# A change to a kernel

A Trainium2 kernel in raw Bass. Each change is traced through the code before it is run; then its result is given, and at the end why.

## The inputs

From the reference program:

~~~python
kernel_name = 'mk_seq_postln_d2_jaxref_r8_4a166e'
~~~

The reference program's inputs, by name, type and shape:

~~~text
L0_attn_hidden: float32 [4, 1024, 128]
L0_attn_norm1_w: float32 [128]
L0_attn_norm2_w: float32 [128]
L0_attn_g_wq: float32 [128, 128]
L0_attn_g_kv_down: float32 [128, 32]
L0_attn_g_k_up: float32 [32, 32]
L0_attn_g_v_up: float32 [32, 32]
L0_attn_g_wo: float32 [128, 128]
L0_attn_l_wq: float32 [128, 128]
L0_attn_l_wk: float32 [128, 32]
L0_attn_l_wv: float32 [128, 32]
L0_attn_l_wo: float32 [128, 128]
L0_ffn_Wg: float32 [128, 8]
L0_ffn_bg: float32 [8]
L0_ffn_W1: float32 [8, 128, 512]
L0_ffn_b1: float32 [8, 512]
L0_ffn_W2: float32 [8, 512, 128]
L0_ffn_b2: float32 [8, 128]
L1_attn_W_q: float32 [128, 64]
L1_attn_W_k: float32 [128, 64]
L1_attn_W_v: float32 [128, 64]
L1_attn_W_o: float32 [64, 128]
L1_ffn_wqkv: float32 [2, 128, 1536]
L1_ffn_q_scale: float32 [2, 64]
L1_ffn_k_scale: float32 [2, 64]
L1_ffn_wo: float32 [2, 512, 128]
L1_ffn_ln_g: float32 [2, 128]
L1_ffn_ln_b: float32 [2, 128]
L1_ffn_w1: float32 [2, 128, 682]
L1_ffn_b1: float32 [2, 682]
L1_ffn_w2: float32 [2, 341, 128]
L1_ffn_b2: float32 [2, 128]
~~~

## The kernel

This version passes the check below. Parts that the changes do not touch are left out, as marked.

~~~python
import numpy as np
import concourse.bass as bass
from concourse import mybir
from concourse.alu_op_type import AluOpType as ALU
from contextlib import ExitStack
ACT = mybir.ActivationFunctionType
AX = mybir.AxisListType.X
F32, F16, BF16, I32 = mybir.dt.float32, mybir.dt.float16, mybir.dt.bfloat16, mybir.dt.int32
B, S, D = 4, 1024, 128
NT = S // 128
H, KV, HD = 16, 4, 8
GQ = H // KV
# ... lines 13 to 18 left out
NH, DH, W2 = 8, 64, 64
INNER = NH * DH
DEPTH = 2
# ... lines 22 to 25 left out
def constant_tables():
# ... lines 27 to 32 left out
    kk = np.arange(64)[None, :]
# ... lines 34 to 60 left out
    sg = np.concatenate([-ss[:, :DH // 2], ss[:, DH // 2:]], 1)
# ... lines 62 to 68 left out
    def add(self, kind, *key):
        k = self.next[kind] % self.size[kind]
        self.next[kind] += 1
        n = self.used.get((kind, k), 0)
        self.used[(kind, k)] = n + 1
        assert key not in self.at, key
        self.at[key] = (kind, k, n)
# ... lines 76 to 81 left out
def plan():
# ... lines 83 to 111 left out
    for i in range(2 * E + 1):
        if i < 2 * E:
            t.add("D", "h", i, 0)
            t.add("D", "h", i, 1)
        if i > 0:
            t.add("H", "eo", i - 1)
    t.add("D", "GT")
    t.add("D", "b2")
    t.add("D", "toT", 3)
    for n in ("lq", "lk", "lkv", "lv"):
        t.add("D", n)
    t.add("H", "lM")
    for n in ("ls", "lo", "loT", "lwo"):
# ... lines 125 to 142 stand in the diff
            for c in range(len(CH)):
                t.add("D", "fw1", l, hb, c)
            t.add("H", "fw2", l, hb)
    return t
def build(nc, A):
    tk = plan()
    ctx = ExitStack()
    with ctx:
        def sb(name, shape, dt=F32):
            return ctx.enter_context(nc.sbuf_tensor(name, shape, dt))
        ident = sb("ident", [128, 128])
# ... lines 154 to 173 left out
        wo = sb("wo", [128, DEPTH, 4, 128])
# ... lines 175 to 177 left out
        xpos = sb("xpos", [128, DEPTH, NT, 2, 2, DH])
        X = sb("X", [128, NT, 128])
        R = sb("R", [128, NT, 128])
# ... lines 181 to 185 left out
        st_m = sb("st_m", [128, 160])
        st_i = sb("st_i", [128, 160], I32)
        st_y = sb("st_y", [128, 160])
# ... lines 189 to 196 left out
        def carve(shape, dt=F32):
            n = int(np.prod(shape[1:]))
            size = {F32: 4, F16: 2}[dt]
            words = (n * size + 31) // 32 * 8
            v = arena[0:shape[0], cursor[0]:cursor[0] + words]
            if dt is F16:
                v = v.bitcast(F16)
            v = v[:, 0:n]
            cursor[0] += words
            assert cursor[0] * 4 <= arena_bytes, cursor[0] * 4
            names = "abcde"[:len(shape) - 1]
            if len(shape) > 2:
                v = v.rearrange(f"p ({' '.join(names)}) -> p {' '.join(names)}", **{c: s for c, s in zip(names[1:], shape[2:])})
            return v
# ... lines 211 to 218 left out
        OT = carve([128, KV, 512])
# ... lines 220 to 225 left out
        hbuf = [carve([128, HC, 512]) for _ in range(3)]
        GT = carve([E, S])
        cursor[0] = 0
        lqT, lkT, lvT, lz, lqz = (carve([HL, S]) for _ in range(5))
        lm = [carve([128, S]) for _ in range(3)]
        lone = carve([HL, S])
        lkt = carve([128, NT, HL])
        lvt = carve([128, NT, HL])
        lM = carve([HL, NT, HL])
        lA = carve([128, NT, 128])
# ... lines 236 to 242 stand in the diff
        fqT = [carve([128, 4, 128]) for _ in range(2)]
        fkT = [carve([128, 4, 192]) for _ in range(2)]
        V = [carve([128, INNER]) for _ in range(5)]
        Vsh = [carve([128, INNER]) for _ in range(5)]
        fP = [carve([128, NH, 128]) for _ in range(2)]
# ... lines 248 to 257 stand in the diff
        frd = sb("frd", [128, 2, NH])
        PD = [ctx.enter_context(nc.psum_tensor(f"PD{i}", [128, 1024], F32)) for i in range(3)]
        PH = [ctx.enter_context(nc.psum_tensor(f"PH{i}", [128, 512], F32)) for i in range(2)]
        sems = {}
        def sg(name):
            if name not in sems:
                sems[name] = ctx.enter_context(nc.semaphore("s_" + name))
            return sems[name]
        def slot(*key):
            kind, k, n = tk.at[key]
            return (PD if kind == "D" else PH)[k]
        def fill(pe, *key):
            kind, k, n = tk.at[key]
            if n:
                pe.wait_ge(sg(f"free_{kind}{k}"), n)
            return (PD if kind == "D" else PH)[k][:, :]
        def filled(*key):
            kind, k, n = tk.at[key]
            return sg(f"full_{kind}{k}")
        def read(eng, *key):
            kind, k, n = tk.at[key]
            eng.wait_ge(sg(f"full_{kind}{k}"), n + 1)
            return (PD if kind == "D" else PH)[k][:, :]
        def freed(*key):
            kind, k, n = tk.at[key]
            return sg(f"free_{kind}{k}")
# ... lines 284 to 340 left out
        with nc.Block() as block:
            @block.sync
            def _(sp):
                for dst, src in loads:
                    sp.dma_start(dst, src).then_inc(sg("weights"), 16)
            @block.gpsimd
            def _(pool):
# ... lines 348 to 351 left out
            def _(dve):
# ... lines 353 to 381 left out
            def _(pe):
                pe.wait_ge(sg("weights"), 16 * len(loads))
                pe.transpose(PH[0][0:LAT, 0:128], raw["g_kv_down"], ident[:, :]).then_inc(sg("w_down"), 1)
# ... lines 385 to 393 left out
        with nc.Fori(0, B) as b:
            with nc.Block() as block:
                @block.sync
                def _(sp):
                    src = x_in[bass.ds(b, 1)].rearrange("b (T u w q) d -> (b u) q T w d", T=4, u=4, w=2)
# ... lines 399 to 401 left out
                    for u in range(4):
                        for T in range(4):
                            sp.dma_start(Xv[32 * u:32 * u + 32, T], src[u, :, T]).then_inc(sg("x_in"), 16)
# ... lines 405 to 417 left out
                    for u in range(4):
                        for T in range(4):
                            sp.dma_start(dst[u, :, T], Nv[32 * u:32 * u + 32, T]).then_inc(sg("x_out"), 16)
                    sp.wait_ge(sg("x_out"), 256)
                @block.tensor
                def _(pe):
# ... lines 424 to 426 left out
                    def to_t(i, src, place):
                        pe.wait_ge(sg("src"), i + 1)
# ... lines 429 to 431 left out
                        ins.then_inc(filled("toT", i), 1)
# ... lines 433 to 437 left out
                    for a in range(2):
# ... lines 439 to 441 left out
                        for i in range(2):
# ... lines 443 to 446 left out
                            ins.then_inc(filled("qkv", a, i), 1)
                        if a == 1:
# ... lines 449 to 454 left out
                            ins.then_inc(filled("vwin"), 1)
                        pe.wait_ge(sg("split"), a + 1)
                        for i in range(2):
                            p = fill(pe, "qT", a, i).bitcast(F16).rearrange("p (j n) -> p j n", j=2)
                            for j in range(2):
                                for t in range(NT):
                                    src = Qs[:, t, 2 * i + j].rearrange("p s n -> p (s n)")
                                    ins = pe.transpose(p[:, j, 128 * t:128 * t + 128], src, ident16[:, :])
                            ins.then_inc(filled("qT", a, i), 1)
                        for i in range(2):
                            p = fill(pe, "kT", a, i).bitcast(F16).rearrange("p (j n) -> p j n", j=2)
                            for j in range(2):
                                for t in range(NT):
                                    src = Kpad[:, t, 2 * i + j].rearrange("p s g d -> p (s g d)")
                                    ins = pe.transpose(p[:, j, 128 * t:128 * t + 128], src, ident16[:, :])
                            ins.then_inc(filled("kT", a, i), 1)
# ... lines 471 to 473 left out
                        for half in range(2):
                            if a == 0:
                                units = attention_units(0, half)
                                ready = []
                                def values(g, kc, first):
# ... lines 479 to 491 left out
                                    if kc == kcs - 1:
                                        ins.then_inc(filled("O", 0, half, g), 1)
                                lag = None
                                for (g, kc, jp) in units:
# ... lines 496 to 508 left out
                                    ins.then_inc(filled("S", 0, half, g, kc, jp), 1)
# ... lines 510 to 515 left out
                                for i in range(2):
# ... lines 517 to 522 left out
                                    ins.then_inc(filled("Ot", 0, half, i), 1)
                            else:
                                first = nP
                                for g in range(KV):
# ... lines 527 to 537 left out
                                    ins.then_inc(filled("S", 1, half, g), 1)
# ... lines 539 to 547 left out
                                ins.then_inc(filled("O", 1, half), 1)
# ... lines 549 to 554 left out
                                ins.then_inc(filled("Ot", 1, half, 0), 1)
# ... lines 556 to 559 left out
                            ins.then_inc(filled("At", a, half), 1)
# ... lines 561 to 565 left out
                            ins.then_inc(filled("wo", a, half), 1)
# ... lines 567 to 571 left out
                    ins.then_inc(filled("gate"), 1)
                    for i in range(2 * E + 1):
                        if i < 2 * E:
                            hb, e = divmod(i, E)
                            for k in range(2):
# ... lines 577 to 581 left out
                                ins.then_inc(filled("h", i, k), 1)
                        if i > 0:
# ... lines 584 to 591 left out
                            ins.then_inc(filled("eo", i - 1), 1)
# ... lines 593 to 596 left out
                    ins.then_inc(filled("GT"), 1)
# ... lines 598 to 601 left out
                    ins.then_inc(filled("b2"), 1)
                    to_t(3, X, in_order)
                    pe.wait_ge(sg("xT"), 4)
                    def project(name, w):
# ... lines 606 to 609 left out
                        ins.then_inc(filled(name), 1)
# ... lines 611 to 616 left out
                    ins.then_inc(filled("lkv"), 1)
# ... lines 618 to 622 left out
                    ins.then_inc(filled("lM"), 1)
# ... lines 624 to 628 left out
                    ins.then_inc(filled("ls"), 1)
# ... lines 630 to 637 left out
                    ins.then_inc(filled("lo"), 1)
                    pe.wait_ge(sg("l_O"), 1)
                    p = fill(pe, "loT")
                    for t in range(NT):
                        ins = pe.transpose(by_tiles(p[0:HL, :], t), lO[:, t, :], ident[:, :])
                    ins.then_inc(filled("loT"), 1)
                    pe.wait_ge(sg("l_OT"), 1)
                    p = fill(pe, "lwo")
                    for t in range(NT):
                        ins = pe.matmul(p[:, 128 * t:128 * t + 128], lOT[:, 128 * t:128 * t + 128], lwo[:, :], start=True, stop=True)
                    ins.then_inc(filled("lwo"), 1)
# ... lines 649 to 655 stand in the diff
                                    ins = pe.matmul(p[:, 512 * k:512 * k + 512], hT[:, 128 * i:128 * i + 128],
                                                    wqkv[:, l, 512 * k:512 * k + 512], start=True, stop=True)
                                ins.then_inc(filled("fqk", l, i), 1)
# ... lines 659 to 680 stand in the diff
                                        c = 512 * (h % 2) + 128 * (h // 2)
                                        ins = pe.matmul(p[64 * w:64 * w + 64, c:c + 128],
                                                        fqT[k % 2][r:r + 64, h // 2, 64 * w:64 * w + 64],
# ... lines 684 to 694 stand in the diff
                                p = fill(pe, "fO", l, t)
                                for h in range(NH):
                                    for w in range(2):
                                        vv = (Vsh if w == 0 else V)[k % 5]
                                        ins = pe.matmul(p[64 * w:64 * w + 64, 64 * h:64 * h + 64],
# ... lines 700 to 719 stand in the diff
                        for t in range(NT):
                            ins = pe.transpose(p[:, 128 * t:128 * t + 128], hT[:, 128 * t:128 * t + 128], ident[:, :])
                        ins.then_inc(filled("toT", 6 + 4 * l), 1)
                        to_t(7 + 4 * l, N, by_tiles)
                        pe.wait_ge(sg("xT"), 5 + l)
                        for hb in range(2):
                            for c, (c0, m) in enumerate(CH):
                                p = fill(pe, "fw1", l, hb, c)
# ... lines 728 to 730 left out
                                ins.then_inc(filled("fw1", l, hb, c), 1)
                            pe.wait_ge(sg("U"), (2 * l + hb + 1) * len(CH))
# ... lines 733 to 739 left out
                            ins.then_inc(filled("fw2", l, hb), 1)
# ... lines 741 to 755 left out
                def _(act):
                    def out_xT(i, k):
                        p = read(act, "toT", i)
                        act.activation(xT[:, PAD:PAD + S], p, ACT.Copy).then_inc(freed("toT", i), 1)
# ... lines 760 to 763 left out
                    for a in range(2):
                        out_xT(a, a)
                        act.wait_ge(sg("set"), 7)
                        for i in range(2):
                            p = read(act, "qkv", a, i).rearrange("p (t n) -> p t n", t=4)
                            if a == 0:
                                act.activation(Vaug[:, 4 * i:4 * i + 4, :, 0:HD],
                                               p[:, :, 160:192].rearrange("p t (g d) -> p t g d", g=KV), ACT.Copy).then_inc(sg("V_part"), 1)
                            act.activation(QK[:, 4 * i:4 * i + 4, :], p[:, :, 0:160], ACT.Copy).then_inc(sg("qk"), 1)
# ... lines 773 to 778 left out
                        else:
                            p = read(act, "vwin").rearrange("p (u n) -> p u n", u=16)
                            for w in range(2):
                                act.activation(Vwin[64 * w:64 * w + 64, :, :, w, 0:HD],
                                               p[64 * w:64 * w + 64, :, 0:32].rearrange("p u (g d) -> p u g d", g=KV),
                                               ACT.Copy).then_inc(sg("V_part"), 1)
# ... lines 785 to 788 left out
                        for s in range(2):
                            act.activation(Qs[:, :, :, s, :], QR[:, :, 0:128].rearrange("p t (j n) -> p t j n", j=GQ),
                                           ACT.Copy).then_inc(sg("q_hi"), 1)
                        for i in range(2):
                            p = read(act, "qT", a, i).bitcast(F16).rearrange("p (j n) -> p j n", j=2)
                            act.activation(QT[:, 2 * i:2 * i + 2, :], p, ACT.Copy).then_inc(sg("QT"), 1)
                            act.wait_ge(sg("QT"), 2 * a + i + 1)
                            act.sem_inc(freed("qT", a, i), 1)
                        for half in range(2):
                            for u in attention_units(a, half):
# ... lines 799 to 806 left out
                                act.activation(pb[:, :, 0:n], p[:, :, 0:n], ACT.Exp, scale=INV_SQRT_HD).then_inc(freed("S", a, half, *u), 1)
# ... lines 808 to 811 left out
                            act.activation(AT, p, ACT.Copy).then_inc(sg("AT"), 1)
# ... lines 813 to 816 left out
                    act.activation(gtmp[1][:, :, :], gtmp[0][:, :, :], ACT.Exp).then_inc(sg("g_exp"), 1)
                    for i in range(2 * E):
# ... lines 819 to 821 left out
                        for k in range(2):
                            p = read(act, "h", i, k)
                            for c in range(2):
                                hc = 2 * k + c
                                act.activation(hbuf[i % 3][:, hc, :], p[:, 512 * c:512 * c + 512], ACT.Gelu_apprx_tanh,
                                               bias=b1[:, e, hc:hc + 1]).then_inc(sg("gelu"), 1)
# ... lines 828 to 830 left out
                    act.activation(GT, p[0:E, :], ACT.Copy).then_inc(sg("GT"), 1)
# ... lines 832 to 834 left out
                    for i in range(3):
                        act.wait_ge(sg("l_min"), i + 1)
                        if i < 2:
                            act.activation(lm[i][0:HL, :], lm[i][0:HL, :], ACT.Exp).then_inc(sg("l_exp"), 1)
                        else:
                            act.activation(lm[i][:, 0:NT * HL], lm[i][:, 0:NT * HL], ACT.Exp).then_inc(sg("l_exp"), 1)
                    p = read(act, "lv")
                    act.activation(lvT, p[0:HL, :], ACT.Copy).then_inc(sg("l_v"), 1)
# ... lines 843 to 845 left out
                    act.activation(lOT, p[0:HL, :], ACT.Copy).then_inc(sg("l_OT"), 1)
                    act.wait_ge(sg("l_OT"), 1)
                    act.sem_inc(freed("loT"), 1)
                    for l in range(DEPTH):
                        def shifted(i, k):
                            p = read(act, "toT", i)
                            act.activation(hT[0:64, :], p[0:64, :], ACT.Copy).then_inc(sg("h_part"), 1)
                            act.activation(hT[64:128, 1:S], p[64:128, 0:S - 1], ACT.Copy).then_inc(sg("h_part"), 1)
                            act.wait_ge(sg("h_part"), 2 * k)
# ... lines 855 to 872 stand in the diff
                                    read(act, "fO", (k - 5) // NT, (k - 5) % NT)
                                    act.wait_ge(sg(f"v_shift{(k - 4) % 5}"), 32 * ((k - 4) // 5 + 1))
# ... lines 875 to 915 stand in the diff
                            for c, (c0, m) in enumerate(CH):
                                p = read(act, "fw1", l, hb, c)
                                k = (2 * l + hb) * len(CH) + c
                                if k >= 2:
                                    act.wait_ge(sg("U"), k - 1)
                                act.activation(GL[k % 2][0:m, :], p[0:m, 512:1024], ACT.Gelu,
                                               bias=fb1[0:m, l, 1, c:c + 1]).then_inc(sg("GL"), 1)
                @block.vector
                def _(dve):
                    chain = [0]
                    def link(ins):
                        chain[0] += 1
                        ins.then_inc(sg("dve_chain"), 1)
                        dve.wait_ge(sg("dve_chain"), chain[0])
                    def rsqrt(n):
                        m, y, t = st_m[:, 0:n], st_y[:, 0:n], st_t[:, 0:n]
                        link(dve.tensor_scalar(st_i[:, 0:n], m.bitcast(I32), 1, None, ALU.logical_shift_right))
                        link(dve.tensor_scalar(y.bitcast(I32), st_i[:, 0:n], -1.0, 1597463007.0, ALU.mult, ALU.add))
                        for _ in range(3):
                            link(dve.tensor_tensor(t, y, y, ALU.mult))
                            link(dve.scalar_tensor_tensor(out=t, in0=t, scalar=-0.5, in1=m, op0=ALU.mult, op1=ALU.mult))
                            link(dve.scalar_tensor_tensor(out=y, in0=t, scalar=1.5, in1=y, op0=ALU.add, op1=ALU.mult))
# ... lines 938 to 950 left out
                    def signal(name):
                        dve.sem_inc(sg(name), 1)
                    dve.wait_ge(sg("x_in"), 256)
                    for a in range(2):
                        src = (X, R)[a][:, :, :]
# ... lines 956 to 1005 left out
                        for half in range(2):
                            Av = At.rearrange("p t (g j d) -> p t g j d", g=KV, j=GQ)
                            if a == 0:
                                for g in range(KV):
# ... lines 1010 to 1013 left out
                                    ov = OT[:, g, :].rearrange("p (T w u q) -> p T w u q", T=2, u=4, w=2)
# ... lines 1015 to 1046 left out
                            dve.sem_inc(freed("wo", a, half), 1)
# ... lines 1048 to 1133 left out
                    link(dve.reciprocal(st_y[:, 0:NT], st_a[:, 0:NT]))
                    link(dve.tensor_tensor(lO, p[:, :, 0:HL], per_token(HL), ALU.mult))
                    dve.sem_inc(freed("lo"), 1)
                    signal("l_O")
                    p = read(dve, "lwo").rearrange("p (t n) -> p t n", t=NT)
                    link(dve.tensor_tensor(R[:, :, :], X[:, :, :], p, ALU.add))
                    dve.sem_inc(freed("lwo"), 1)
                    layer_norm(R[:, :, :], X[:, :, :])
# ... lines 1142 to 1196 stand in the diff
                                for r in range(2):
                                    ins = dve.tensor_tensor(fO[0].rearrange("p (h r n) -> p r h n", h=4, r=2)[:, r],
                                                            p.rearrange("p (h r) n -> p r h n", r=2)[:, r],
                                                            frd[:, k % 2, 4 * r:4 * r + 4].unsqueeze(2).to_broadcast([128, 4, DH]), ALU.mult)
# ... lines 1201 to 1210 stand in the diff
                        signal("src")
                        signal("src")
                        for hb in range(2):
                            if l or hb:
                                read(dve, "fw2", l if hb else l - 1, 1 - hb)
                            link(dve.memset(U[64:96, 2, :], 1.0))
# ... lines 1217 to 1233 left out
                def _(pool):
# ... lines 1235 to 1239 left out
                    pool.wait_ge(sg("set"), 4)
                    pool.memset(Vwin[0:64, :, :, 0, HD:HD + 1], 1.0).then_inc(sg("set"), 1)
                    pool.wait_ge(sg("set"), 5)
# ... lines 1243 to 1251 stand in the diff
                    for s in sems.values():
                        sp.sem_clear(s)
_INS = ['L0_attn_hidden', 'L0_attn_norm1_w', 'L0_attn_norm2_w', 'L0_attn_g_wq', 'L0_attn_g_kv_down', 'L0_attn_g_k_up',
# ... lines 1255 to 1276 left out
~~~

## The check

Each version is built for the chip and then run in the instruction-level simulator with its race detector on. The run must end, and the outputs must be finite and agree with the reference within bounds. A version can fail by a data race, a semaphore race, a deadlock, NaN or inf, wrong values, a read of memory that it has not written, or a refusal by the build. The simulator fills memory that was never written with NaN and refuses most reads of bytes that still belong to an earlier tile.

## Change 1, to the kernel above

~~~diff
--- before.py
+++ after.py
@@ -125,18 +125,22 @@
         t.add("D", n)
     for l in range(DEPTH):
         t.add("D", "toT", 4 + 4 * l)
-        for i in range(NT):
+        for i in range(NT + 3):
+            if 0 <= i - 1 < NT:
+                t.add("D", "fT", l, i - 1)
             if i < NT:
                 t.add("D", "fqk", l, i)
                 t.add("H", "fv", l, i)
-            if i % 4 == 3:
-                for j in range(i - 3, i + 1):
-                    t.add("D", "fT", l, j)
-                    t.add("D", "fS", l, j)
-                    t.add("D", "fPT", l, j)
-                    t.add("H", "fO", l, j)
-                    t.add("H", "fOT", l, j)
-                t.add("H", "fwo", l, i // 4)
+            if 0 <= i - 3 < NT:
+                t.add("H", "fOT", l, i - 3)
+            if 0 <= i - 2 < NT:
+                t.add("D", "fPT", l, i - 2)
+            if 0 <= i - 1 < NT:
+                t.add("D", "fS", l, i - 1)
+            if 0 <= i - 2 < NT:
+                t.add("H", "fO", l, i - 2)
+            if i - 3 in (3, 7):
+                t.add("H", "fwo", l, (i - 3) // 4)
         for i in range(1, 4):
             t.add("D", "toT", 4 + 4 * l + i)
         for hb in range(2):
@@ -236,7 +240,7 @@
         lO = carve([128, NT, HL])
         lOT = carve([HL, S])
         cursor[0] = 0
-        QKs = carve([128, 4, 16, DH])
+        QKs = carve([128, 2, 16, DH])
         SQb = carve([128, 16, DH])
         T1 = [carve([128, 16, DH]) for _ in range(2)]
         T2 = carve([128, 16, DH])
@@ -248,10 +252,13 @@
         fPT = [carve([128, NH, 128]) for _ in range(1)]
         fO = [carve([128, INNER]) for _ in range(1)]
         fOT = carve([128, 4, 512])
-        U = QKs.rearrange("p a b c -> p (a b c)")[:, 0:3 * 512].rearrange("p (a b) -> p a b", a=3)
+        U = carve([128, 3, 512])
         GL = [T1[i].rearrange("p a b -> p (a b)")[:, 0:512] for i in range(2)]
-        fss = sb("fss", [128, 4, 16])
-        frn = sb("frn", [128, 4, 16])
+        fss = sb("fss", [128, 16])
+        fm = sb("fm", [128, 2, 16])
+        fi = sb("fi", [128, 16], I32)
+        fy = sb("fy", [128, 2, 16])
+        ft = sb("ft", [128, 16])
         frq = sb("frq", [128, 4, NH])
         fnm = sb("fnm", [128, 2, NH])
         fden = sb("fden", [128, 2, NH])
@@ -649,7 +656,16 @@
                     for l in range(DEPTH):
                         to_t(4 + 4 * l, X, in_order)
                         pe.wait_ge(sg("hT"), 2 * l + 1)
-                        for i in range(NT):
+                        for i in range(NT + 3):
+                            t = i - 1
+                            k = l * NT + t
+                            if 0 <= t < NT:
+                                pe.wait_ge(sg("rot"), 2 * k + 2)
+                                p = fill(pe, "fT", l, t)
+                                for h in range(8):
+                                    ins = pe.transpose(p[:, 128 * h:128 * h + 128],
+                                                       T1[k % 2].rearrange("p a b -> p (a b)")[:, 128 * h:128 * h + 128], ident[:, :])
+                                ins.then_inc(filled("fT", l, t), 1)
                             if i < NT:
                                 p = fill(pe, "fqk", l, i)
                                 for k in range(2):
@@ -659,22 +675,32 @@
                                 p = fill(pe, "fv", l, i)
                                 pe.matmul(p, hT[:, 128 * i:128 * i + 128], wqkv[:, l, 1024:1536],
                                           start=True, stop=True).then_inc(filled("fv", l, i), 1)
-                            if i % 4 != 3:
-                                continue
-                            for t in range(i - 3, i + 1):
-                                k = l * NT + t
-                                pe.wait_ge(sg("rot"), k + 1)
-                                p = fill(pe, "fT", l, t)
-                                for h in range(8):
-                                    ins = pe.transpose(p[:, 128 * h:128 * h + 128],
-                                                       T1[k % 2].rearrange("p a b -> p (a b)")[:, 128 * h:128 * h + 128], ident[:, :])
-                                ins.then_inc(filled("fT", l, t), 1)
+                            t = i - 3
+                            k = l * NT + t
+                            if 0 <= t < NT:
+                                pe.wait_ge(sg("fO"), k + 1)
+                                p = fill(pe, "fOT", l, t)
+                                for h in range(4):
+                                    o = p[:, 128 * h:128 * h + 128].rearrange("p (w u q) -> p u w q", w=2, u=2)
+                                    ins = pe.transpose(o, fO[0][:, 128 * h:128 * h + 128], ident[:, :])
+                                ins.then_inc(filled("fOT", l, t), 1)
+                            t = i - 2
+                            k = l * NT + t
+                            if 0 <= t < NT:
+                                pe.wait_ge(sg("fP"), k + 1)
+                                p = fill(pe, "fPT", l, t)
+                                for h in range(NH):
+                                    ins = pe.transpose(p[:, 128 * h:128 * h + 128], fP[k % 2][:, h, :], ident[:, :])
+                                ins.then_inc(filled("fPT", l, t), 1)
+                            t = i - 1
+                            k = l * NT + t
+                            if 0 <= t < NT:
                                 p = fill(pe, "fS", l, t)
-                                pe.wait_ge(sg("fqkT"), 3 * k + 3)
                                 for n in range(2):
                                     pe.matmul(p[:, 512 * n:512 * n + 512].rearrange("p (a b) -> p a b", b=128), win[:, min(t, 1), :],
                                               identb[:, :].unsqueeze(1).to_broadcast([128, 4, 128]),
                                               start=True, stop=False, skip_group_check=True)
+                                pe.wait_ge(sg("fqkT"), 3 * k + 3)
                                 for h in range(NH):
                                     r = 64 * (h % 2)
                                     for w in range(2):
@@ -684,11 +710,9 @@
                                                         fkT[k % 2][r:r + 64, h // 2, 64 * w:64 * w + 128],
                                                         start=False, stop=True, skip_group_check=True)
                                 ins.then_inc(filled("fS", l, t), 1)
-                                pe.wait_ge(sg("fP"), k + 1)
-                                p = fill(pe, "fPT", l, t)
-                                for h in range(NH):
-                                    ins = pe.transpose(p[:, 128 * h:128 * h + 128], fP[k % 2][:, h, :], ident[:, :])
-                                ins.then_inc(filled("fPT", l, t), 1)
+                            t = i - 2
+                            k = l * NT + t
+                            if 0 <= t < NT:
                                 pe.wait_ge(sg("fPT"), k + 1)
                                 pe.wait_ge(sg("v_tile"), k + 1)
                                 pe.wait_ge(sg(f"v_shift{k % 5}"), 32 * (k // 5 + 1))
@@ -700,20 +724,15 @@
                                                         fPT[0][:, 4 * (h % 2) + h // 2, 64 * w:64 * w + 64], vv[:, 64 * h:64 * h + 64],
                                                         start=True, stop=True, skip_group_check=True)
                                 ins.then_inc(filled("fO", l, t), 1)
-                                pe.wait_ge(sg("fO"), k + 1)
-                                p = fill(pe, "fOT", l, t)
-                                for h in range(4):
-                                    o = p[:, 128 * h:128 * h + 128].rearrange("p (w u q) -> p u w q", w=2, u=2)
-                                    ins = pe.transpose(o, fO[0][:, 128 * h:128 * h + 128], ident[:, :])
-                                ins.then_inc(filled("fOT", l, t), 1)
-                            g = i // 4
-                            pe.wait_ge(sg("fOT"), l * NT + i + 1)
-                            p = fill(pe, "fwo", l, g)
-                            for t in range(4):
-                                for c in range(4):
-                                    ins = pe.matmul(p[:, 128 * t:128 * t + 128], fOT[:, c, 128 * t:128 * t + 128], wo[:, l, c, :],
-                                                    start=(c == 0), stop=(c == 3))
-                            ins.then_inc(filled("fwo", l, g), 1)
+                            if i - 3 in (3, 7):
+                                g = (i - 3) // 4
+                                pe.wait_ge(sg("fOT"), l * NT + 4 * g + 4)
+                                p = fill(pe, "fwo", l, g)
+                                for t in range(4):
+                                    for c in range(4):
+                                        ins = pe.matmul(p[:, 128 * t:128 * t + 128], fOT[:, c, 128 * t:128 * t + 128], wo[:, l, c, :],
+                                                        start=(c == 0), stop=(c == 3))
+                                ins.then_inc(filled("fwo", l, g), 1)
                         to_t(5 + 4 * l, X, in_order)
                         pe.wait_ge(sg("hT"), 2 * l + 2)
                         p = fill(pe, "toT", 6 + 4 * l)
@@ -855,18 +874,29 @@
                             act.sem_inc(freed("toT", i), 1)
                             act.sem_inc(sg("hT"), 1)
                         shifted(4 + 4 * l, 2 * l + 1)
-                        for i in range(NT):
+                        for i in range(NT + 3):
+                            t = i - 1
+                            k = l * NT + t
+                            if 0 <= t < NT:
+                                p = read(act, "fT", l, t).rearrange("p (h n) -> p h n", h=8)
+                                if k >= 1:
+                                    read(act, "fS", (k - 1) // NT, (k - 1) % NT)
+                                act.activation(fkT[k % 2][:, :, 64:192], p[:, 4:8, :], ACT.Copy).then_inc(sg("fqkT"), 1)
+                                act.activation(fqT[k % 2], p[:, 0:4, :], ACT.Copy).then_inc(sg("fqkT"), 1)
+                                before = p[:, 4:8, 64:128] if t == 0 else fkT[(k - 1) % 2][:, :, 128:192]
+                                act.activation(fkT[k % 2][:, :, 0:64], before, ACT.Copy).then_inc(sg("fqkT"), 1)
+                                act.wait_ge(sg("fqkT"), 3 * k + 3)
+                                act.sem_inc(freed("fT", l, t), 1)
                             if i < NT:
                                 k = l * NT + i
                                 p = read(act, "fqk", l, i)
                                 if k > 0:
                                     act.wait_ge(sg("f_ss"), k)
                                 act.activation(SQb.rearrange("p a b -> p (a b)"), p, ACT.Square).then_inc(sg("f_sq"), 1)
-                                if k >= 4:
-                                    act.wait_ge(sg("f_prod"), k - 3)
-                                act.activation(QKs[:, i % 4].rearrange("p a b -> p (a b)"), p, ACT.Copy).then_inc(sg("f_qk"), 1)
+                                if k >= 2:
+                                    act.wait_ge(sg("f_prod"), 2 * (k - 1))
+                                act.activation(QKs[:, k % 2].rearrange("p a b -> p (a b)"), p, ACT.Copy).then_inc(sg("f_qk"), 1)
                                 act.wait_ge(sg("f_qk"), k + 1)
-                                act.wait_ge(sg("f_sq"), k + 1)
                                 act.sem_inc(freed("fqk", l, i), 1)
                                 p = read(act, "fv", l, i)
                                 if k >= 5:
@@ -875,41 +905,40 @@
                                 act.activation(V[k % 5], p, ACT.Copy).then_inc(sg("v_tile"), 1)
                                 act.wait_ge(sg("v_tile"), k + 1)
                                 act.sem_inc(freed("fv", l, i), 1)
-                            if i % 4 != 3:
-                                continue
-                            for t in range(i - 3, i + 1):
-                                k = l * NT + t
-                                p = read(act, "fT", l, t).rearrange("p (h n) -> p h n", h=8)
-                                if k >= 1:
-                                    read(act, "fS", (k - 1) // NT, (k - 1) % NT)
-                                act.activation(fqT[k % 2], p[:, 0:4, :], ACT.Copy).then_inc(sg("fqkT"), 1)
-                                act.activation(fkT[k % 2][:, :, 64:192], p[:, 4:8, :], ACT.Copy).then_inc(sg("fqkT"), 1)
-                                if t == 0:
-                                    act.activation(fkT[k % 2][:, :, 0:64], p[:, 4:8, 64:128], ACT.Copy).then_inc(sg("fqkT"), 1)
-                                else:
-                                    act.activation(fkT[k % 2][:, :, 0:64], fkT[(k - 1) % 2][:, :, 128:192], ACT.Copy).then_inc(sg("fqkT"), 1)
-                                act.wait_ge(sg("fqkT"), 3 * k + 3)
-                                act.sem_inc(freed("fT", l, t), 1)
+                            t = i - 3
+                            k = l * NT + t
+                            if 0 <= t < NT:
+                                p = read(act, "fOT", l, t)
+                                if k and t % 4 == 0:
+                                    read(act, "fwo", (k - 4) // NT, ((k - 4) % NT) // 4)
+                                ov = fOT.rearrange("p c (T w n) -> p c T w n", T=2, w=2)[:, :, (t % 4) // 2, :, 64 * (t % 2):64 * (t % 2) + 64]
+                                act.activation(ov, p.rearrange("p (c w n) -> p c w n", c=4, w=2), ACT.Copy).then_inc(sg("fOT"), 1)
+                                act.wait_ge(sg("fOT"), k + 1)
+                                act.sem_inc(freed("fOT", l, t), 1)
+                            t = i - 2
+                            k = l * NT + t
+                            if 0 <= t < NT:
+                                p = read(act, "fPT", l, t)
+                                if k:
+                                    read(act, "fO", (k - 1) // NT, (k - 1) % NT)
+                                act.activation(fPT[0].rearrange("p a b -> p (a b)"), p, ACT.Copy).then_inc(sg("fPT"), 1)
+                                act.wait_ge(sg("fPT"), k + 1)
+                                act.sem_inc(freed("fPT", l, t), 1)
+                            t = i - 1
+                            k = l * NT + t
+                            if 0 <= t < NT:
                                 p = read(act, "fS", l, t)
                                 act.wait_ge(sg("f_nb"), k + 1)
                                 if k >= 2:
                                     read(act, "fPT", (k - 2) // NT, (k - 2) % NT)
                                     act.wait_ge(sg("f_rd"), k - 1)
                                 for h in range(NH):
-                                    ins = act.activation(fP[k % 2][:, h, :], p[:, 128 * h:128 * h + 128], ACT.Exp,
-                                                         bias=fnm[:, k % 2, h:h + 1], scale=frq[:, t % 4, h:h + 1],
-                                                         accum_out=fden[:, k % 2, h:h + 1])
-                                    ins.then_inc(sg("f_exp"), 1)
+                                    act.activation(fP[k % 2][:, h, :], p[:, 128 * h:128 * h + 128], ACT.Exp,
+                                                   bias=fnm[:, k % 2, h:h + 1], scale=frq[:, k % 4, h:h + 1],
+                                                   accum_out=fden[:, k % 2, h:h + 1]).then_inc(sg("f_exp"), 1)
                                 act.wait_ge(sg("f_exp"), NH * (k + 1))
                                 act.sem_inc(freed("fS", l, t), 1)
                                 act.sem_inc(sg("fP"), 1)
-                                p = read(act, "fOT", l, t)
-                                if t == 4 or (l and t == 0):
-                                    read(act, "fwo", (k - 4) // NT, ((k - 4) % NT) // 4)
-                                ov = fOT.rearrange("p c (T w n) -> p c T w n", T=2, w=2)[:, :, (t % 4) // 2, :, 64 * (t % 2):64 * (t % 2) + 64]
-                                act.activation(ov, p.rearrange("p (c w n) -> p c w n", c=4, w=2), ACT.Copy).then_inc(sg("fOT"), 1)
-                                act.wait_ge(sg("fOT"), k + 1)
-                                act.sem_inc(freed("fOT", l, t), 1)
                         shifted(5 + 4 * l, 2 * l + 2)
                         out_xT(7 + 4 * l, 4 + l)
                         for hb in range(2):
@@ -1142,55 +1171,12 @@
                     signal("src")
                     link(dve.tensor_copy(R[:, :, :], X[:, :, :]))
                     for l in range(DEPTH):
-                        for i in range(NT):
-                            if i < NT:
-                                k = l * NT + i
-                                dve.wait_ge(sg("f_sq"), k + 1)
-                                link(dve.tensor_reduce(fss[:, i % 4, :], SQb, AX, ALU.add))
-                                signal("f_ss")
-                            if i in (3, 7):
-                                fl = lambda v: v.rearrange("p a b -> p (a b)")
-                                link(dve.tensor_scalar(st_m[:, 0:64], fl(fss[:, :, :]), 1e-24, None, ALU.max))
-                                rsqrt(64)
-                                sy = st_y[:, 0:64].rearrange("p (a b) -> p a b", a=4)
-                                dve.tensor_scalar(frq[:, :, :].rearrange("p a (r h) -> p a r h", r=2),
-                                                  sy[:, :, 0:NH].rearrange("p a (h r) -> p a r h", r=2), 8.0, None, ALU.mult)
-                                link(dve.tensor_copy(frn[:, :, :], sy))
-                            if i % 4 != 3:
-                                continue
-                            for t in range(i - 3, i + 1):
-                                k = l * NT + t
-                                dve.wait_ge(sg("f_qk"), k + 1)
-                                src = QKs[:, t % 4]
-                                kk = src[:, NH:16, :]
-                                link(dve.tensor_tensor(kk, kk, frn[:, t % 4, NH:16].unsqueeze(2).to_broadcast([128, NH, DH]), ALU.mult))
-                                if k >= 2:
-                                    read(dve, "fT", (k - 2) // NT, (k - 2) % NT)
-                                if k:
-                                    dve.wait_ge(sg("rot"), k)
-                                for s in range(2):
-                                    hs = slice(NH * s, NH * s + NH)
-                                    dve.tensor_tensor(T1[k % 2][:, hs, :], src[:, hs, :],
-                                                      xpos[:, l, t, 0, s:s + 1, :].to_broadcast([128, NH, DH]), ALU.mult)
-                                    for hh in range(2):
-                                        a0, b0 = 32 * hh, 32 * (1 - hh)
-                                        ins = dve.tensor_tensor(T2[:, hs, a0:a0 + 32], src[:, hs, b0:b0 + 32],
-                                                                xpos[:, l, t, 1, s:s + 1, a0:a0 + 32].to_broadcast([128, NH, 32]), ALU.mult)
-                                link(ins)
-                                signal("f_prod")
-                                p = read(dve, "fS", l, t).rearrange("p (h n) -> p h n", h=NH)
-                                if k >= 2:
-                                    dve.wait_ge(sg("fP"), k - 1)
-                                link(dve.tensor_reduce(fnm[:, k % 2, :], p, AX, ALU.max, negate=True))
-                                link(dve.tensor_tensor(fnm[:, k % 2, :], fnm[:, k % 2, :], frq[:, t % 4, :], ALU.mult))
-                                signal("f_nb")
-                                dve.wait_ge(sg("fP"), k + 1)
+                        for i in range(NT + 3):
+                            t = i - 3
+                            k = l * NT + t
+                            if 0 <= t < NT:
                                 link(dve.reciprocal(frd[:, k % 2, :], fden[:, k % 2, :]))
                                 signal("f_rd")
-                                p = read(dve, "fPT", l, t)
-                                link(dve.tensor_copy(fPT[0].rearrange("p a b -> p (a b)"), p))
-                                dve.sem_inc(freed("fPT", l, t), 1)
-                                signal("fPT")
                                 p = read(dve, "fO", l, t).rearrange("p (h n) -> p h n", h=NH)
                                 if k:
                                     read(dve, "fOT", (k - 1) // NT, (k - 1) % NT)
@@ -1201,10 +1187,49 @@
                                 link(ins)
                                 dve.sem_inc(freed("fO", l, t), 1)
                                 signal("fO")
-                            g = i // 4
-                            p = read(dve, "fwo", l, g).rearrange("p (t n) -> p t n", t=4)
-                            link(dve.tensor_tensor(X[:, 4 * g:4 * g + 4, :], X[:, 4 * g:4 * g + 4, :], p, ALU.add))
-                            dve.sem_inc(freed("fwo", l, g), 1)
+                            if i < NT:
+                                k = l * NT + i
+                                dve.wait_ge(sg("f_sq"), k + 1)
+                                link(dve.tensor_reduce(fss[:, :], SQb, AX, ALU.add))
+                                signal("f_ss")
+                                if k >= 2:
+                                    dve.wait_ge(sg("f_rn"), k - 1)
+                                link(dve.tensor_scalar(fm[:, k % 2, :], fss[:, :], 1e-24, None, ALU.max))
+                                link(dve.tensor_scalar(fi[:, :], fm[:, k % 2, :].bitcast(I32), 1, None, ALU.logical_shift_right))
+                                link(dve.tensor_scalar(fy[:, k % 2, :].bitcast(I32), fi[:, :], -1.0, 1597463007.0, ALU.mult, ALU.add))
+                                signal("f_guess")
+                                if k >= 2:
+                                    read(dve, "fT", (k - 2) // NT, (k - 2) % NT)
+                                if k:
+                                    dve.wait_ge(sg("rot"), 2 * k)
+                                dve.wait_ge(sg("f_qk"), k + 1)
+                                src = QKs[:, k % 2]
+                                for s in range(2):
+                                    hs = slice(NH * s, NH * s + NH)
+                                    x = src[:, hs, :]
+                                    if s:
+                                        dve.wait_ge(sg("f_rn"), k + 1)
+                                        link(dve.tensor_tensor(x, x, fy[:, k % 2, NH:16].unsqueeze(2).to_broadcast([128, NH, DH]), ALU.mult))
+                                    dve.tensor_tensor(T1[k % 2][:, hs, :], x, xpos[:, l, i, 0, s:s + 1, :].to_broadcast([128, NH, DH]), ALU.mult)
+                                    link(dve.tensor_tensor(T2[:, hs, :].rearrange("p h (a b) -> p h a b", a=2),
+                                                           x.rearrange("p h (a b) -> p h a b", a=2)[:, :, ::-1, :],
+                                                           xpos[:, l, i, 1, s:s + 1, :].rearrange("p o (a b) -> p o a b", a=2).to_broadcast([128, NH, 2, 32]),
+                                                           ALU.mult))
+                                    signal("f_prod")
+                            t = i - 1
+                            k = l * NT + t
+                            if 0 <= t < NT:
+                                p = read(dve, "fS", l, t).rearrange("p (h n) -> p h n", h=NH)
+                                if k >= 2:
+                                    dve.wait_ge(sg("fP"), k - 1)
+                                link(dve.tensor_reduce(fnm[:, k % 2, :], p, AX, ALU.max, negate=True))
+                                link(dve.tensor_tensor(fnm[:, k % 2, :], fnm[:, k % 2, :], frq[:, k % 4, :], ALU.mult))
+                                signal("f_nb")
+                            if i - 3 in (3, 7):
+                                g = (i - 3) // 4
+                                p = read(dve, "fwo", l, g).rearrange("p (t n) -> p t n", t=4)
+                                link(dve.tensor_tensor(X[:, 4 * g:4 * g + 4, :], X[:, 4 * g:4 * g + 4, :], p, ALU.add))
+                                dve.sem_inc(freed("fwo", l, g), 1)
                         signal("src")
                         p = read(dve, "toT", 6 + 4 * l).rearrange("p (t n) -> p t n", t=NT)
                         layer_norm(p, N[:, :, :], free=freed("toT", 6 + 4 * l))
@@ -1243,9 +1268,27 @@
                     pool.memset(Vwin[64:128, :, :, 1, HD:HD + 1], 1.0).then_inc(sg("set"), 1)
                     pool.wait_ge(sg("set"), 6)
                     pool.memset(Vwin[0:WIN, 0:1, :, 0, HD:HD + 1], 0.0).then_inc(sg("set"), 1)
+                    steps = [0]
+                    def link(ins):
+                        steps[0] += 1
+                        ins.then_inc(sg("pool_chain"), 1)
+                        pool.wait_ge(sg("pool_chain"), steps[0])
                     for k in range(DEPTH * NT):
-                        pool.wait_ge(sg("f_prod"), k + 1)
-                        pool.tensor_tensor(T1[k % 2], T1[k % 2], T2, ALU.add).then_inc(sg("rot"), 1)
+                        pool.wait_ge(sg("f_guess"), k + 1)
+                        m, y = fm[:, k % 2, :], fy[:, k % 2, :]
+                        for _ in range(3):
+                            link(pool.tensor_tensor(ft[:, :], y, y, ALU.mult))
+                            link(pool.scalar_tensor_tensor(out=ft[:, :], in0=ft[:, :], scalar=-0.5, in1=m, op0=ALU.mult, op1=ALU.mult))
+                            link(pool.scalar_tensor_tensor(out=y, in0=ft[:, :], scalar=1.5, in1=y, op0=ALU.add, op1=ALU.mult))
+                        if k >= 4:
+                            pool.wait_ge(sg("fP"), k - 3)
+                        link(pool.tensor_scalar(frq[:, k % 4, :].rearrange("p (r h) -> p r h", r=2),
+                                                y[:, 0:NH].rearrange("p (h r) -> p r h", r=2), 8.0, None, ALU.mult))
+                        pool.sem_inc(sg("f_rn"), 1)
+                        for s in range(2):
+                            pool.wait_ge(sg("f_prod"), 2 * k + s + 1)
+                            hs = slice(NH * s, NH * s + NH)
+                            pool.tensor_tensor(T1[k % 2][:, hs, :], T1[k % 2][:, hs, :], T2[:, hs, :], ALU.add).then_inc(sg("rot"), 1)
             with nc.Block() as block:
                 @block.sync
                 def _(sp):
~~~

### Trace

1. Hunks in order.
- Plan: slot order becomes a skewed pipeline, `for i in range(NT + 3)`, with fT at i-1, fqk/fv at i, fOT at i-3, fPT at i-2, fS at i-1, fO at i-2 and fwo at i=6 and 10.
- Buffers: QKs shrinks to two slots, U gets its own carve, and fss/frn become fss, fm, fi, fy, ft.
- PE: the same stages, skewed; "rot" now counts two per tile.
- ACT: skewed; it takes over the fPT evacuation; the f_sq wait before freeing fqk goes; f_prod counts two per tile.
- DVE: skewed; batch rsqrt removed; only a first guess per tile; reciprocal moves to stage i-3; several waits removed.
- Pool: Newton steps, frq and rotation halves, with the new `pool_chain`, `f_guess` and `f_rn`.

2. Plan against PE order. At a middle trip i=4 the plan adds fT(3), fqk(4), fv(4), fOT(1), fPT(2), fS(3), fO(2). PE fills fT(3), fqk(4), fv(4), fOT(1), fPT(2), fS(3), fO(2). The orders agree, and fwo comes last in both, so the slot counters match the issue order.

3. Space. QKs goes from 4096 to 2048 words and U adds 3·512 = 1536, so the carve shrinks by 512 words. The sb tensors go from 64+64 to 16+32+16+32+16 = 112 words. Growth is nil.

4. Can the slots lock up? Three D slots carry fT(i-1), fqk(i), fPT(i-2), fS(i-1). fS(i-1) reuses the slot of fT(i-1), which ACT frees at the head of its trip i. fqk(i+1) reuses fPT(i-2), freed by ACT in trip i. Two H slots, at a middle trip such as i=4: fO(i-2) reuses fv(i), freed by ACT; fOT(i-2) reuses fO(i-2), freed by DVE at the head of trip i+1. ACT's exps at trip i wait for `f_nb` k+1, which DVE gives at trip i after the products; those need `f_rn`, and pool needs only `fP` k-3. Each wait points to work issued earlier, so no cycle appears.

5. QKs with two slots. For k=2 ACT waits `f_prod` >= 2, meaning both halves of tile 0; for k=5, 8, which is tiles 0 to 3. DVE signals each half after its linked T2 product, and the in-place `x` multiply precedes it. Slot k%2 is therefore free.

6. fqk freed without the f_sq wait: could Square still be reading PSUM? Square and the copy stand on the same ACT queue, which the Trainium skill (PSUM page) describes as strict FIFO. The copy that raises f_qk comes after Square, so its completion at k+1 covers the bank reads.

7. T1 and T2. DVE writes T1[k%2] after `read(dve, "fT", ...)` of k-2, when PE has finished reading that buffer. T2 is single, and the wait `rot` >= 2k means both pool additions of k-1 are complete. Pool reads half s only after f_prod 2k+s+1. PE waits `rot` 2k+2. All ordered.

8. fm, fy, frq. DVE rewrites fm/fy slot k%2 after `f_rn` >= k-1, given after pool's linked steps of k-2. Pool rewrites frq[k%4] after fP >= k-3, meaning the exps of k-4 are done; DVE's own frq read for k-4 precedes its f_nb. DVE reads fy for keys after f_rn k+1. Pool's dependent steps each pass through `link`, so the eight cores are held apart. Operands are all in SBUF. These close.

9. fPT and fOT on ACT. fPT[0] is overwritten after the fO of k-1 is full, so PE has read it. fOT columns are rewritten at t%4 == 0 after the fwo of the earlier group. U no longer aliases QKs; GL still aliases T1, and its writes follow the PE transposes through the later fw1 chain.

10. DVE removed waits. The old body had `dve.wait_ge(sg("fP"), k + 1)` directly before `link(dve.reciprocal(frd[:, k % 2, :], fden[:, k % 2, :]))`. The new body begins trip i with that reciprocal for tile i-3, with no wait. fden is written by ACT through `accum_out=fden[:, k % 2, h:h + 1]`. Does something else order the two?

11. First trip with a reciprocal, i=3, tile 0. At DVE trip 2 `read(dve, "fS", l, t)` took fS(1). PE trip 2 issued fS(1) after `pe.wait_ge(sg("fP"), k + 1)` for tile 0. So exps(0) → fP → PE → fS(1) → DVE: ordered. Middle trip i=6, tile 3: DVE trip 5 read fS(4), which PE trip 5 issued after fP of tile 3. Ordered again.

12. Last trip, i=10, tile 7 (NT=8). The link used above would be fS(8), which does not exist: at DVE trip 9, t = i-1 = 8 fails `0 <= t < NT`. Trip 9 holds only the stage i-3 for tile 6: reciprocal(6), `read` of fO(6), `read` of fOT(5), two multiplies, signals.

13. Do those reads carry exps(7)? PE issues fOT(5) and fO(6) in trip 8. That trip waits for fP up to tile 6 (`t = i - 2`) and for the fPT(6) copy. ACT trip 8 does the fPT(6) copy before the exps of tile 7. PE first waits for fP(7) in trip 9, before fPT(7). DVE first meets that through fO(7), whose `read` stands after reciprocal(7). The DVE waits in the `i < NT` part, f_rn or f_prod among them, are absent for i >= 8, and the fP wait of trip 8 covers only tiles up to 5. Hence nothing orders ACT's eight accumulator writes into fden[:, 1, :] with the DVE read of the same 8 words.

14. Does timing hide it? After f_nb(7), ACT runs eight exps while DVE needs only a reciprocal, fO(6) and two multiplies. An overlap is plausible; tile 5's stale denominators would be finite but wrong. The missing order holds on every schedule, in both layers.

15. Ranking: the unordered fden access at layer 0, tile 7 is certain and is met in the first batch pass. Wrong values could only follow from it. No deadlock or build refusal appears in the printed lines. The forecast is a data race on fden between ACT's exp accumulators and DVE's reciprocal at the end of the skewed loop.

Verdict before the run: it fails with a data race (chance of passing: 6 in 100).

### Result

The version was refused by the build.

~~~text
ValueError: I-6739: Engine Pool is invalid for TensorScalarPtr instruction. Must be DVE. A scalar_tensor_tensor runs only on the Vector engine (DVE), and the compiler refuses the program. Use nc.vector.scalar_tensor_tensor
  line 1317, in kernel: build(nc, handles)
  line 1258, in build: @block.gpsimd
  line 1281, in _: link(pool.scalar_tensor_tensor(out=ft[:, :], in0=ft[:, :], scalar=-0.5, in1=m, op0=ALU.mult, op1=ALU.mult))
~~~

## Trying a fix

The build refuses `pool.scalar_tensor_tensor` at line 1281: the message says this instruction runs only on DVE. The change moved the three Newton steps from `rsqrt` on DVE to Pool, and kept both fused forms. The second, which computes `(ft + 1.5) * y`, would be refused next. A repair that keeps the steps on Pool must compute `y * (1.5 - 0.5 * m * y * y)` there without that instruction. Plain `tensor_tensor` products and one immediate `tensor_scalar` do so, each through `link`, and the work stays on Pool as the change intended. Separately, steps 10 to 13 show `fden` of tile 7 read without order. In trip 10 the reciprocal follows only reads of tiles up to 6, so it needs the removed wait for `fP` at k + 1 again.

~~~diff
--- before.py
+++ after.py
@@ -1176,4 +1176,5 @@
                             k = l * NT + t
                             if 0 <= t < NT:
+                                dve.wait_ge(sg("fP"), k + 1)
                                 link(dve.reciprocal(frd[:, k % 2, :], fden[:, k % 2, :]))
                                 signal("f_rd")
@@ -1279,6 +1280,7 @@
                         for _ in range(3):
                             link(pool.tensor_tensor(ft[:, :], y, y, ALU.mult))
-                            link(pool.scalar_tensor_tensor(out=ft[:, :], in0=ft[:, :], scalar=-0.5, in1=m, op0=ALU.mult, op1=ALU.mult))
-                            link(pool.scalar_tensor_tensor(out=y, in0=ft[:, :], scalar=1.5, in1=y, op0=ALU.add, op1=ALU.mult))
+                            link(pool.tensor_tensor(ft[:, :], ft[:, :], m, ALU.mult))
+                            link(pool.tensor_scalar(ft[:, :], ft[:, :], -0.5, 1.5, ALU.mult, ALU.add))
+                            link(pool.tensor_tensor(y, ft[:, :], y, ALU.mult))
                         if k >= 4:
                             pool.wait_ge(sg("fP"), k - 3)
~~~

Both fused calls are gone, and the four linked steps keep the Newton arithmetic. `pool_chain` reaches 13 per tile, 208 in all. The `fP` wait orders all eight accumulators before the reciprocal; ACT's exps for that tile need only `f_nb` from an earlier DVE trip, so no cycle arises. The remaining risks are whether Pool accepts the immediate `tensor_scalar`, the reversed slice in the T2 product, and an order hidden in left-out lines. Chance of passing: 80 in 100.

The patched version passed the check.

The run confirms that Pool accepts the two-immediate `tensor_scalar` and that the four-step form agrees with the reference in the simulator; the patched version was not run on a chip. No run tested the `fP` wait alone, so its need rests on steps 10 to 13.

The patch cures the fault. It costs three more Pool steps per tile; the wait adds order only for tile 7, since earlier tiles already had it.

"follows only reads of tiles up to 6" is false: DVE trip 8 read `fS` of tile 7, before its exps. "need only `f_nb`" is false too: the exps also wait for `fS`, `fPT` of k-2 and `f_rd`, without a cycle.

## Why change 1 failed

The rule that decides the case comes from the build's message: the fused two-tensor form with a scalar belongs to the Vector engine alone. The refusal comes while the program is being built, so no semaphore or data order plays a part. Before the change both calls stood inside `rsqrt` under `dve`, where they are legal.

The order mended beside it has its own rule: a read of what another engine wrote needs a wait that the writes precede. Before the change, the `fP` wait directly in front of the reciprocal gave this order for each tile.

On a chip. The build refuses this version, so no program exists and nothing reaches a chip.

The trace in hindsight. Step 8 went wrong. It followed the Pool steps for ordering and closed with "Operands are all in SBUF. These close." Memory placement was tested, but whether Pool accepts each opcode was not. The printed code gave the cue: such calls stand on `dve` in `rsqrt`, and the change writes them under `pool`. Step 15's "No deadlock or build refusal appears" therefore had, for the build refusal, only the space count of step 3 and the memory placement of step 8 behind it.

Step 6 rests on an inference: the skill's strict FIFO describes ScalarE's queue, and Square's completion before the copy's was inferred from it. The patched version passed without the `f_sq` wait, so the run does not contradict the step. Two details are also wrong without changing a conclusion. Step 4 says that Pool needs only `fP` k-3, but Pool also waits for `f_guess` and `f_prod`. Step 13 calls `f_prod` a DVE wait, but DVE signals it and Pool and ACT wait for it.

The fden gap of steps 10 to 14 recounts correctly. It was never run by itself: the build stopped first, and the patched version closes it together with the refusal. Step 15 ranked that gap first although a build refusal comes before any race.

To carry over. When arithmetic moves from the Vector engine to Pool, check each instruction by name for whether Pool accepts it, before tracing order; here the fused `scalar_tensor_tensor` was refused while `tensor_tensor` and `tensor_scalar` built in the patched version.
